# A change to a kernel

A Trainium2 kernel in raw Bass. Each change is traced through the code before it is run; then its result is given, and at the end why.

## The inputs

From the reference program:

~~~python
kernel_name = 'mk_sandwich_d1_jaxref_r4_a9de32'
_drawn_inputs = setup_inputs
def setup_inputs(seed: int=0):
    np.random.seed(seed)
    _w = jnp.asarray
    def _L0_attn_setup():
        import jax, jax.numpy as jnp
        import numpy as np
        B, S, D, H = (2, 512, 512, 16)
        HD = D // H
        SCALE = 1.0 / np.sqrt(D).astype(np.float32)
        key = jax.random.key(seed)
        k1, k2, k3 = jax.random.split(key, 3)
        x = jax.random.normal(k1, (B, S, D), dtype=jnp.float32)
        W_qkv = jax.random.normal(k2, (3 * D, D), dtype=jnp.float32) * (1.0 / np.sqrt(D))
        W_proj = jax.random.normal(k3, (D, D), dtype=jnp.float32) * (1.0 / np.sqrt(D))
        return {'x': x, 'W_qkv': W_qkv, 'W_proj': W_proj}
    _L0_attn_in = _L0_attn_setup()
    def _L0_ffn_setup():
        import jax, jax.numpy as jnp
        import numpy as np
        B, S, D = (2, 512, 512)
        MOE_D = 352
        E = 16
        K = 6
        ALPHA = 0.001
        def _moe_forward(x, gate_w, w_gate, w_up, w_down):
            b, s, d = x.shape
            T = b * s
            h = x.reshape(T, d)
            logits = h @ gate_w.T
            scores = jax.nn.softmax(logits.astype(jnp.float32), axis=-1)
            topk_w, topk_idx = jax.lax.top_k(scores, K)
            cw = jnp.zeros((T, E), jnp.float32)
            cw = cw.at[jnp.arange(T)[:, None], topk_idx].add(topk_w)
            y = jnp.zeros((T, d), x.dtype)
            for e in range(E):
                g = h @ w_gate[e].T
                u = h @ w_up[e].T
                out = jax.nn.silu(g) * u @ w_down[e].T
                y = y + cw[:, e:e + 1].astype(x.dtype) * out
            counts = jnp.sum(jax.nn.one_hot(topk_idx.reshape(b, s * K), E, dtype=jnp.float32), axis=1)
            ce = counts * (E / (s * K))
            scores_bse = scores.reshape(b, s, E)
            aux = jnp.mean(jnp.sum(ce * scores_bse.mean(axis=1), axis=1)) * ALPHA
            return (y.reshape(b, s, d), aux)
        key = jax.random.key(seed)
        ks = jax.random.split(key, 5)
        sd = 1.0 / np.sqrt(D)
        sm = 1.0 / np.sqrt(MOE_D)
        return {'x': jax.random.normal(ks[0], (B, S, D), jnp.float32), 'gate_w': jax.random.normal(ks[1], (E, D), jnp.float32) * sd, 'w_gate': jax.random.normal(ks[2], (E, MOE_D, D), jnp.float32) * sd, 'w_up': jax.random.normal(ks[3], (E, MOE_D, D), jnp.float32) * sd, 'w_down': jax.random.normal(ks[4], (E, D, MOE_D), jnp.float32) * sm}
    _L0_ffn_in = _L0_ffn_setup()
    _d = {'L0_attn_x': _L0_attn_in['x'], 'L0_attn_W_qkv': _L0_attn_in['W_qkv'], 'L0_attn_W_proj': _L0_attn_in['W_proj'], 'L0_ffn_gate_w': _L0_ffn_in['gate_w'], 'L0_ffn_w_gate': _L0_ffn_in['w_gate'], 'L0_ffn_w_up': _L0_ffn_in['w_up'], 'L0_ffn_w_down': _L0_ffn_in['w_down']}
    _x0 = _d['L0_attn_x']
    _d['L0_attn_x'] = jax.random.normal(jax.random.fold_in(jax.random.key(seed), 1), (1, 2048, 512), dtype=_x0.dtype)
    del _x0
    return _d
def setup_inputs(seed=0):
    import zlib
    import numpy as np
    out = dict(_drawn_inputs(seed))
    spreads = {}
    factors = {}
    for name, (base, spread) in spreads.items():
        noise = np.random.default_rng([zlib.crc32(name.encode()), seed]).standard_normal(out[name].shape)
        drawn = base * np.exp(spread * noise) if base else spread * noise
        out[name] = jnp.asarray(drawn.astype(out[name].dtype))
    for name, factor in factors.items():
        out[name] = (out[name] * factor).astype(out[name].dtype)
    return out
~~~

## The kernel

This version passes the check below. Parts that the changes do not touch are left out, as marked.

~~~python
from contextlib import ExitStack
import numpy as np
import concourse.bass as bass
from concourse import mybir
F32 = mybir.dt.float32
F32R = mybir.dt.float32r
ALU = mybir.AluOpType
ACT = mybir.ActivationFunctionType
AX_X = mybir.AxisListType.X
P = 128
T, D, H = 2048, 512, 16
HD = D // H
# ... lines 13 to 15 left out
NB = 512
NTB = T // NB
# ... lines 18 to 21 left out
VW = 2 * HD + 1
# ... lines 23 to 33 left out
assert F % GROUP == 0 and E * F % (2 * P) == 0 and D == NB
def stepped(eng, first, loops, unroll, total, step):
    for t in range(first):
        step(t, t)
    with eng.Fori(0, loops) as i:
        for k in range(unroll):
            step(i * unroll + (first + k), first + k)
    for t in range(first + loops * unroll, total):
        step(t, t)
def at_first(t):
    return isinstance(t, int) and t == 0
def inside(t, offset, total):
    return not isinstance(t, int) or 0 <= t + offset < total
# ... lines 47 to 58 left out
QA = 12
NPC_A = sum(1 for qb, _ in PIECES if qb < QA)
# ... lines 61 to 75 left out
def piece_keys(n):
    qb, kb = PIECES[n]
    return qb, kb, kb * NB, min((kb + 1) * NB, (qb + 1) * P)
# ... lines 79 to 97 left out
def embed_qkv(nc, ctx, space, x_dram, wqkv_dram, rows, v_all, ident, ln_consts, qk_dram, multi, stack1, early_landed,
              head0_max_landed, parked, masks):
    sb = lambda n, s, d: space.enter_context(nc.sbuf_tensor(n, s, d))
    pb = lambda n, s: space.enter_context(nc.psum_tensor(n, s, F32))
    spent = [place for places in parked for place in places]
    def sem(n):
        spent.append(ctx.enter_context(nc.semaphore(n)))
        return spent[-1]
# ... lines 106 to 124 left out
    vp = pb("e_vp", [P, 2, NB])
    qp = pb("e_qp", [P, 2, NB])
# ... lines 127 to 148 left out
    def sync_part(sp):
# ... lines 150 to 156 left out
        def tile(t, k):
# ... lines 158 to 160 left out
            chunk = (KC - 1 if isinstance(t, int) else k - 4) if k in QK_LOADS_AT else None
            if chunk is not None and inside(t, -2, 4):
                cols = slice((t - 2) * D, (t - 1) * D) if isinstance(t, int) else bass.ds((t - k) * P, D)
# ... lines 164 to 169 left out
        def park(n, k, q, f, tb):
# ... lines 171 to 174 left out
            for part, src in enumerate((qk_hi, qk_lo)):
                sp.dma_start(qk_dram[2 * which + part, row:row + P, tb * NB:(tb + 1) * NB],
# ... lines 177 to 183 left out
    def pool_part(pool):
# ... lines 185 to 191 left out
        nc.gpsimd.memset(f32(v_all[:, :, :, 2 * HD:VW]), 1.0).then_inc(ones_set, 1)
# ... lines 193 to 199 left out
        def split(q, chunk):
            done = wqk_hi_count[0] = wqk_hi_count[0] + 1
# ... lines 202 to 204 left out
            pool.wait_ge(wqk_hi_done, done)
# ... lines 206 to 208 left out
        def step(t, k):
            inverse_deviation(t, k)
            if isinstance(t, int) and t >= NT - KC:
# ... lines 212 to 238 left out
    def act_part(act):
        for v in range(VPIECES):
            act.wait_ge(wv_landed[v], 16)
            nc.scalar.activation(w_hi[v], w_raw[:, :, 2 * D + v * PIECE:2 * D + (v + 1) * PIECE],
                                 ACT.Copy).then_inc(wv_hi_done, 1)
            if v == 0:
                act.wait_ge(tp_ready, 1)
                nc.scalar.activation(xt_hi[:, 0], tp[:, 0], ACT.Copy).then_inc(xt_hi_done, 1)
        act.wait_ge(ones_set, 1)
        def high_parts(t, k):
            if inside(t, 0, NT) and not at_first(t):
# ... lines 250 to 253 left out
                nc.scalar.activation(xt_hi[:, k % 2], tp[:, k % 2], ACT.Copy).then_inc(xt_hi_done, 1)
            if inside(t, -1, NT):
                act.wait_ge(v_ready, t)
                nc.scalar.activation(v_all[:, :, bass.ds(t - 1, 1), 0:HD].rearrange("p h a c -> p (h a) c"),
                                     vp[:, (k - 1) % 2, :].rearrange("p (h c) -> p h c", h=H),
                                     ACT.Copy).then_inc(v_hi_done, 1)
        stepped(act, 4, 2, 4, NT + 1, high_parts)
        def unit_high(n, k, q, f, tb):
# ... lines 262 to 264 left out
            nc.scalar.activation(qk_hi[n % QK_RING], qp[:, k, :], ACT.Copy).then_inc(unit_hi_done, 1)
        qk_units(unit_high)
    def dve_part(dve):
# ... lines 268 to 287 left out
        def low_parts(t, k):
# ... lines 289 to 297 left out
            if inside(t, -1, NT):
                dve.wait_ge(v_hi_done, t)
                v_tile = v_all[:, :, bass.ds(t - 1, 1), :].rearrange("p h a c -> p (h a) c")
                nc.vector.tensor_tensor(v_tile[:, :, HD:2 * HD],
                                        vp[:, (k - 1) % 2, :].rearrange("p (h c) -> p h c", h=H),
# ... lines 303 to 315 left out
        def unit_low(n, k, q, f, tb):
# ... lines 317 to 319 left out
            for i in head0_pieces(n):
                piece(i)
# ... lines 322 to 326 left out
        def piece(i):
            qb, kb, k0, k1 = piece_keys(i)
            dve.wait_ge(piece_ready, i + 1)
            nc.vector.reduce_max(part_max[:, qb, kb:kb + 1], vp[:, i % 2, 0:k1 - k0], AX_X).then_inc(piece_done, 1)
# ... lines 331 to 335 left out
            dst, n = (max_a, QA) if part == "a" else (max_b, NT - QA)
            dve.wait_ge(max_turned, 1 if part == "a" else 2)
            nc.vector.tensor_scalar(dst, tp[0:n, 0, 0, :], -1.0, None, ALU.mult).then_inc(max_out, 1)
        dve.wait_ge(tp_ready, NT)
        nc.vector.memset(part_max, LOWEST).then_inc(maxima_cleared, 1)
        dve.wait_ge(maxima_cleared, 1)
        qk_units(unit_low)
    def pe_part(pe):
        pe.wait_ge(ident_made, 2)
        def transpose_tile(t, k):
            pe.wait_ge(xn_ready, t + 1)
            if inside(t, -2, NT):
                pe.wait_ge(xt_lo_done, t - 1)
            for c in range(KC):
                last = nc.tensor.transpose(tp[:, k % 2, c, :], xn[:, k % 2, c * P:(c + 1) * P], ident[:])
            last.then_inc(tp_ready, 1)
        def values(t, k):
            if inside(t, 1, NT) and not at_first(t):
                transpose_tile(t + 1, k + 1)
            pe.wait_ge(xt_lo_done, t + 1)
            if inside(t, -2, NT):
                pe.wait_ge(v_lo_done, t - 1)
            for v in range(VPIECES):
                if at_first(t):
                    pe.wait_ge(wv_lo_done, v + 1)
                    if v == 1:
                        transpose_tile(1, 1)
                last = three_passes(nc, vp[:, k % 2, v * PIECE:(v + 1) * PIECE],
                                    lambda c: (xt_hi[:, k % 2, c], xt_lo[:, k % 2, c], w_hi[v][:, c], w_lo[v][:, c]), KC)
            last.then_inc(v_ready, 1)
        transpose_tile(0, 0)
        stepped(pe, 4, 2, 4, NT, values)
        def unit(n, k, q, f, tb):
            if n == 0:
                for slot in range(2):
                    pe.wait_ge(xT_copied[slot], 32 * NT // 2)
            pe.wait_ge(wqk_lo_done, KC + q)
            if n >= 2:
                pe.wait_ge(unit_lo_done, n - 1)
            cols, toks = slice(f * P, (f + 1) * P), slice(tb * NB, (tb + 1) * NB)
            pieces = list(head0_pieces(n - 1))
            for c in range(KC):
                last = three_passes(nc, qp[:, k, :],
                                    lambda c: (w_hi[slot_of(q)][:, c, cols], w_lo[slot_of(q)][:, c, cols],
                                               xT_hi[:, c, toks], xT_lo[:, c, toks]), KC, (c,))
                if c == KC - 1:
                    last.then_inc(unit_ready, 1)
                for i in pieces[c:c + 1]:
                    piece(i)
                if c == 1:
                    for part in head0_turned_at(n - 1):
                        turn_maxima(part)
        def piece(i):
            qb, kb, k0, k1 = piece_keys(i)
            if i == 0:
                pe.wait_ge(early_landed[0], 16 * KQ_LOADS)
                pe.wait_ge(v_lo_done, NT)
                pe.wait_ge(masks_step, MASK_STEPS)
            if i >= 2:
                pe.wait_ge(piece_done, i - 1)
            diagonal = k1 == (qb + 1) * P
            last = nc.tensor.matmul(vp[:, i % 2, 0:k1 - k0], multi[0:K_ROWS, 1, qb * P:(qb + 1) * P],
                                    multi[0:K_ROWS, 0, k0:k1], start=True, stop=not diagonal)
            if diagonal:
                last = nc.tensor.matmul(vp[:, i % 2, k1 - k0 - P:k1 - k0], masks["ident_r"][:], masks["mask_q"][:],
                                        start=False, stop=True)
            last.then_inc(piece_ready, 1)
        def turn_maxima(part):
            lo, hi = (0, QA) if part == "a" else (QA, NT)
            pe.wait_ge(row_max_done, 1 if part == "a" else 2)
            if part == "a":
                pe.wait_ge(xt_lo_done, NT)
            else:
                pe.wait_ge(max_out, 1)
            nc.tensor.transpose(tp[0:hi - lo, 0, 0, :], row_max[:, lo:hi], ident[:]).then_inc(max_turned, 1)
        qk_units(unit)
    return (sync_part, pool_part, act_part, dve_part, pe_part), (unit_ready, unit_lo_done, head0_ones), spent
S_TILES = [(j, kp, 2 * P * max(0, kp - 2 * j)) for j in range(NTB) for kp in range(2 * j + 2)]
NS = len(S_TILES)
J_FIRST = [next(t for t, s in enumerate(S_TILES) if s[0] == j) for j in range(NTB)]
J_LAST = [max(t for t, s in enumerate(S_TILES) if s[0] == j) for j in range(NTB)]
LAG = 4
RING = 5
PIECES_AT = (0, 0, 0, 0, 0, 3, 3, 3, 3, 3, 2, 3, 2, 3, 2, 3, 3, 3, 2, 2)
PIECES_AT_FIRST = (1, 1, 1, 2, 2, 3, 3, 3, 3, 2, 1, 2, 1, 2, 2, 2, 2, 2, 3, 2)
assert sum(PIECES_AT) == sum(PIECES_AT_FIRST) == NPC and NS == len(PIECES_AT) == len(PIECES_AT_FIRST) and NS % RING == 0
def pieces_at(t, first, last):
    table = PIECES_AT_FIRST if first else PIECES_AT
    return [] if last else list(range(sum(table[:t]), sum(table[:t + 1])))
def first_part_done(first):
    table = PIECES_AT_FIRST if first else PIECES_AT
# ... lines 427 to 435 stand in the diff
def hi_dve_tiles(h):
    return HI_DVE_LAST if isinstance(h, int) and h == H - 1 else HI_DVE
def lo_pool_tiles(h):
    return LO_POOL_LAST if isinstance(h, int) and h == H - 1 else LO_POOL
def whole_tiles(h):
    return WHOLE_LAST if isinstance(h, int) and h == H - 1 else WHOLE
def count_before(which, t):
    return sum(1 for s in which if s < t)
def attention(nc, ctx, rows, v_all, ident, qk_dram, multi, stack1, early_landed, head0_max_landed, parked, masks, flat, wproj_dram,
              wgate_dram, wproj_landed, units, spent):
    sb = lambda n, s, d: ctx.enter_context(nc.sbuf_tensor(n, s, d))
    pb = lambda n, s: ctx.enter_context(nc.psum_tensor(n, s, F32))
    sem = lambda n: ctx.enter_context(nc.semaphore(n))
    ks = [multi[:, 0, :], stack1[0][:, :]]
    qs = [multi[:, 1, :], stack1[1][:, :]]
    vs = [sb(f"v_head{p}", [P, NT, VW], F32R) for p in range(2)]
    prob = sb("prob", [P, RING, 2, NB], F32)
    prob_hi = sb("prob_hi", [P, RING, 2, NB], F32R)
    prob_lo = sb("prob_lo", [P, RING, 2, NB], F32R)
    o_sb = sb("o_sb", [VW, 2, NB], F32)
    ident_r, mask_q, mask_k = (masks[n] for n in ("ident_r", "mask_q", "mask_k"))
    part_max = sb("part_max", [P, NT, NTB], F32)
    row_max = sb("row_max", [P, NT], F32)
    max_rows = sb("max_rows", [QA, P], F32R)
    max_rows_b = sb("max_rows_b", [NT - QA, P], F32R)
    recip = sb("recip", [P, NTB, 1], F32)
    o_sum = sb("o_sum", [P, NTB, HD], F32)
    sp_ = pb("a_sp", [P, 2, 2, NB])
    mp = pb("a_mp", [P, 2, NB])
    op = pb("a_op", [P, NB])
    shared = pb("a_shared", [P, NB])
    maxima_cleared = sem("a_maxima_cleared")
    kq_near_landed, kq_far_landed = [[sem(f"a_kq_{n}_landed{p}") for p in range(2)] for n in ("near", "far")]
    v_landed = [sem(f"a_v_landed{p}") for p in range(2)]
    max_a_landed = [sem(f"a_max_a_landed{p}") for p in range(2)]
    max_b_landed = [sem(f"a_max_b_landed{p}") for p in range(2)]
    piece_ready, piece_done = sem("a_piece_ready"), sem("a_piece_done")
    row_max_a, row_max_b = sem("a_row_max_a"), sem("a_row_max_b")
    max_a_out, max_b_out = sem("a_max_a_out"), sem("a_max_b_out")
# ... lines 475 to 481 stand in the diff
        head(0, 0, 0, True, False)
        with eng.Fori(0, (H - 2) // 2) as i:
            head(i * 2 + 1, 1, i, False, False)
            head(i * 2 + 2, 0, i + 1, False, False)
        head(H - 1, 1, (H - 1) // 2, False, True)
    def wait_hi(eng, h, t):
        tiles = hi_dve_tiles(h)
        if t in tiles:
            eng.wait_ge(hi_dve, h * len(HI_DVE) + (count_before(tiles, t) + 1))
        else:
            eng.wait_ge(hi_act, h * (NS - len(HI_DVE | WHOLE)) + (t - count_before(tiles | whole_tiles(h), t) + 1))
    def wait_lo(eng, h, t):
        tiles = lo_pool_tiles(h)
        if t in tiles:
            eng.wait_ge(lo_pool, h * len(LO_POOL) + (count_before(tiles, t) + 1))
        else:
            eng.wait_ge(lo_dve, h * (NS - len(LO_POOL | WHOLE)) + (t - count_before(tiles | whole_tiles(h), t) + 1))
    def sync_part(sp):
        def load_head(h, p):
            for cols, landed in ((slice(0, Q_NEAR * P), kq_near_landed[p]), (slice(Q_NEAR * P, T), kq_far_landed[p])):
                for dst, parts in ((ks[p], (2, 3, 2)), (qs[p], (0, 0, 1))):
                    for n, part in enumerate(parts):
                        sp.dma_start(f32(dst[n * HD:(n + 1) * HD, cols]),
                                     qk_dram[part, bass.ds(h * HD, HD), cols]).then_inc(landed, 16)
        def load_v(h, p):
            sp.dma_start(f32(vs[p][:]), f32(v_all[:, bass.ds(h, 1), :, :]).rearrange("p a t c -> p (a t) c")
                         ).then_inc(v_landed[p], 16)
        def send_max_a(p):
            sp.dma_start(f32(qs[p][ROW_MAX:ROW_MAX + 1, 0:QA * P]).rearrange("a (t q) -> a t q", t=QA),
                         f32(max_rows[:, :])).then_inc(max_a_landed[p], 16)
        def send_max_b(p):
            sp.dma_start(f32(qs[p][ROW_MAX:ROW_MAX + 1, QA * P:T]).rearrange("a (t q) -> a t q", t=NT - QA),
                         f32(max_rows_b[:, :])).then_inc(max_b_landed[p], 16)
        assert [s.num for s in spent] == list(range(spent[0].num, spent[0].num + len(spent)))
        sp.wait_ge(units[0], QK_UNITS)
        sp.wait_ge(head0_max_landed, 32)
        load_v(0, 0)
        def head(h, p, visit, first, last):
            if not last:
                if not first:
                    sp.wait_ge(scores_ready, h * NS)
                    load_head(h + 1, 1 - p)
                    sp.wait_ge(pv_done, h * NS)
                load_v(h + 1, 1 - p)
                if first:
                    for places, quarters in zip(parked, (1, 1, 2)):
                        for place in places:
                            sp.wait_ge(place, 32 * PIECE_UNITS // QK_RING * quarters)
            if last:
                sp.wait_ge(scores_ready, h * NS)
                load_projection(sp, flat, wproj_dram, wgate_dram, wproj_landed)
            if not first:
                sp.wait_ge(max_b_out, h)
                send_max_b(p)
            if not last:
                sp.wait_ge(max_a_out, h + 1)
                send_max_a(1 - p)
            if first:
                sp.wait_ge(pv_done, NS // 2)
                sp.wait_ge(out_stored, 1)
                sp.sem_clear(range(spent[0].num, spent[-1].num + 1))
        heads(sp, head)
    def pool_part(pool):
        def store_out(h, g, j):
            pool.wait_ge(out_read, g + 1)
            pool.wait_ge(recip_done, g + 1)
            if isinstance(g, int) and g == 0:
                for place in parked[2]:
                    pool.wait_ge(place, 32 * PIECE_UNITS // QK_RING * 2)
            nc.gpsimd.tensor_tensor(rows[:, NTB * j:NTB * (j + 1), bass.ds(h * HD, HD)], o_sum[:],
                                    recip[:].to_broadcast([P, NTB, HD]), ALU.mult
                                    ).then_inc(out_stored, 1)
        def head(h, p, visit, first, last):
            for t, (j, kp, c0) in enumerate(S_TILES):
                if t in lo_pool_tiles(h):
                    pool.wait_ge(prob_ready, h * NS + (t + 1))
                    wait_hi(pool, h, t)
                    nc.gpsimd.tensor_tensor(prob_lo[:, t % RING, :, c0:NB], prob[:, t % RING, :, c0:NB],
                                            f32(prob_hi[:, t % RING, :, c0:NB]), ALU.subtract).then_inc(lo_pool, 1)
                what = SHARED_AT.get(t)
                if what == NTB - 1 and not first:
                    store_out(h - 1, h * NTB - 1, NTB - 1)
                if what in range(NTB - 1):
                    store_out(h, h * NTB + what, what)
# ... lines 566 to 576 stand in the diff
                act.wait_ge(prob_ready, h * NS + (t + 1))
                nc.scalar.activation(prob_hi[:, t % RING, :, c0:NB], prob[:, t % RING, :, c0:NB],
                                     ACT.Copy).then_inc(hi_act, 1)
        def head(h, p, visit, first, last):
            for t, (j, kp, c0) in enumerate(S_TILES):
                if t == J_LAST[-1] + LAG - NS and not first:
                    copy_out(h * NTB - 1, NTB - 1, h * NS)
                for jj in range(NTB - 1):
                    if t == J_LAST[jj] + LAG:
                        copy_out(h * NTB + jj, jj, h * NS + (J_LAST[jj] + 1))
                act.wait_ge(scores_ready, h * NS + (t + 1))
                if not (first and t < RING):
                    act.wait_ge(pv_done, h * NS + (t + 1 - RING))
                nc.scalar.activation(prob[:, t % RING, :, c0:NB], sp_[:, t % 2, :, c0:NB], ACT.Exp,
# ... lines 591 to 597 stand in the diff
        def piece(h, n):
            qb, kb = PIECES[n]
            width = min(NB, (qb + 1) * P - kb * NB)
            dve.wait_ge(piece_ready, (h - 1) * NPC + (n + 1))
            nc.vector.reduce_max(part_max[:, qb, kb:kb + 1], mp[:, n % 2, 0:width], AX_X).then_inc(piece_done, 1)
        def row_maxima(h, part):
            tiles, count, done = ((slice(0, QA), NPC_A, row_max_a) if part == "a" else
                                  (slice(QA, NT), NPC, row_max_b))
            dve.wait_ge(piece_done, (h - 1) * NPC + count)
            nc.vector.tensor_reduce(row_max[:, tiles], part_max[:, tiles, :], AX_X, ALU.max).then_inc(done, 1)
        def maxima_out(h, part):
            dst, done = (max_rows, max_a_out) if part == "a" else (max_rows_b, max_b_out)
            dve.wait_ge(max_turned, (h - 1) * 2 + (1 if part == "a" else 2))
            nc.vector.tensor_scalar(dst[:, :], shared[0:dst.shape[0], 0:P], -1.0, None, ALU.mult).then_inc(done, 1)
        def read_out(g):
            dve.wait_ge(out_turned, g + 1)
            turned = shared[:, 0:NTB * FW].rearrange("p (a c) -> p a c", c=FW)
            if not (isinstance(g, int) and g == 0):
                dve.wait_ge(out_stored, g)
# ... lines 617 to 622 stand in the diff
                dve.wait_ge(prob_ready, h * NS + (t + 1))
                nc.vector.tensor_copy(prob_hi[:, t % RING, :, c0:NB], prob[:, t % RING, :, c0:NB]).then_inc(hi_dve, 1)
        def low_part(h, t):
            if t in lo_pool_tiles(h) | whole_tiles(h):
                return
            c0 = S_TILES[t][2]
            wait_hi(dve, h, t)
            nc.vector.tensor_tensor(prob_lo[:, t % RING, :, c0:NB], prob[:, t % RING, :, c0:NB],
                                    f32(prob_hi[:, t % RING, :, c0:NB]), ALU.subtract).then_inc(lo_dve, 1)
        def head(h, p, visit, first, last):
            for t, (j, kp, c0) in enumerate(S_TILES):
                if t == 0 and not first:
                    row_maxima(h, "b")
                if t == first_part_done(first) and not last:
                    row_maxima(h + 1, "a")
                pieces = pieces_at(t, first, last)
                for n in pieces[:1]:
                    piece(h + 1, n)
                if t >= 1:
# ... lines 642 to 648 stand in the diff
                elif not first:
                    low_part(h - 1, NS - 1)
                for n in pieces[3:]:
                    piece(h + 1, n)
                what = SHARED_AT.get(t)
                if what == "max_b" and not first:
                    maxima_out(h, "b")
                if what == "max_a" and not last:
                    maxima_out(h + 1, "a")
                if what == NTB - 1 and not first:
                    read_out(h * NTB - 1)
                if what in range(NTB - 1):
                    read_out(h * NTB + what)
        heads(dve, head)
        high_part(H - 1, NS - 1)
        low_part(H - 1, NS - 1)
        return lambda: read_out(H * NTB - 1)
    def pe_part(pe):
        def piece(h, p, n, loads):
            qb, kb = PIECES[n]
            k0, k1 = kb * NB, min((kb + 1) * NB, (qb + 1) * P)
            if n == NPC_NEAR and loads is not None:
                pe.wait_ge(kq_far_landed[p], loads * (16 * KQ_LOADS))
            if not (isinstance(h, int) and h == 1 and n < 2):
                pe.wait_ge(piece_done, (h - 1) * NPC + (n - 1))
            diagonal = k1 == (qb + 1) * P
            last = nc.tensor.matmul(mp[:, n % 2, 0:k1 - k0], qs[p][0:K_ROWS, qb * P:(qb + 1) * P],
                                    ks[p][0:K_ROWS, k0:k1], start=True, stop=not diagonal)
            if diagonal:
                last = nc.tensor.matmul(mp[:, n % 2, k1 - k0 - P:k1 - k0], ident_r[:], mask_q[:],
                                        start=False, stop=True)
            last.then_inc(piece_ready, 1)
        def turn_maxima(h, part):
            tiles, done = (slice(0, QA), row_max_a) if part == "a" else (slice(QA, NT), row_max_b)
            pe.wait_ge(done, h)
            nc.tensor.transpose(shared[0:tiles.stop - tiles.start, 0:P], row_max[:, tiles], ident[:]
# ... lines 685 to 690 stand in the diff
            last.then_inc(out_turned, 1)
        def times_v(h, p, t, parts=(0, 1)):
# ... lines 693 to 698 stand in the diff
                for b in parts:
                    cols = slice(c0 + (P if b and kp >= 2 * j else 0), NB)
                    last = nc.tensor.matmul(op[0:VW, cols], f32(vs[p][:, 2 * kp + b, :]), prob[:, t % RING, b, cols],
                                            start=t == J_FIRST[j] and b == 0, stop=t == J_LAST[j] and b == 1)
                if parts[-1] == 1:
                    last.then_inc(pv_done, 1)
                return
            for part in parts:
                (wait_hi, wait_lo)[part](pe, h, t)
                for b in range(2):
                    cols = slice(c0 + (P if b and kp >= 2 * j else 0), NB)
                    last = nc.tensor.matmul(op[0:VW, cols], vs[p][:, 2 * kp + b, :],
                                            (prob_hi, prob_lo)[part][:, t % RING, b, cols],
                                            start=t == J_FIRST[j] and part == b == 0,
                                            stop=t == J_LAST[j] and part == b == 1)
            if parts[-1] == 1:
                last.then_inc(pv_done, 1)
        def scores(h, p, t):
            j, kp, c0 = S_TILES[t]
            if not (isinstance(h, int) and h == 0 and t < 2):
                pe.wait_ge(prob_ready, h * NS + (t - 1))
            for b in range(2):
                kb = 2 * kp + b
                diagonal = kp >= 2 * j
                skipped = P if diagonal and b and not (isinstance(h, int) and h == 0) else 0
                first = c0 + skipped
                last = nc.tensor.matmul(sp_[:, t % 2, b, first:NB], ks[p][0:ROW_MAX + 1, kb * P:(kb + 1) * P],
                                        qs[p][0:ROW_MAX + 1, j * NB + first:(j + 1) * NB], start=True, stop=not diagonal)
                if diagonal:
                    mask = mask_k[:, :] if b and not skipped else mask_k[:, P:2 * P]
                    last = nc.tensor.matmul(sp_[:, t % 2, b, first:first + mask.shape[1]], ident_r[:], mask,
                                            start=False, stop=True)
            last.then_inc(scores_ready, 1)
        def head(h, p, visit, first, last):
            for t, (j, kp, c0) in enumerate(S_TILES):
                if t == J_FIRST[NTB - 1] and not first:
                    pe.wait_ge(max_b_landed[p], (visit + p) * 16)
                pieces = pieces_at(t, first, last)
                if t == LAG:
                    pe.wait_ge(v_landed[p], visit * 16 + 16)
                if t == 0:
                    if first:
                        pe.wait_ge(head0_max_landed, 32)
                        pe.wait_ge(units[2], 2)
                    else:
                        pe.wait_ge(max_a_landed[p], (visit + p) * 16)
                scores(h, p, t)
                if pieces and pieces[0] == 0:
                    if first:
                        pe.wait_ge(early_landed[1], 16 * KQ_LOADS)
                        pe.wait_ge(units[1], QK_UNITS)
                    else:
                        pe.wait_ge(kq_near_landed[1 - p], (visit + p) * (16 * KQ_LOADS))
                loads = None if first else visit + p
                for part, ahead in ((0, pieces[:1]), (1, pieces[1:2])):
                    for n in ahead:
                        piece(h + 1, 1 - p, n, loads)
                    if t >= LAG:
                        times_v(h, p, t - LAG, (part,))
                    elif not first:
                        times_v(h - 1, 1 - p, NS - LAG + t, (part,))
                for n in pieces[2:]:
                    piece(h + 1, 1 - p, n, loads)
                what = SHARED_AT.get(t)
                if what == "max_b" and not first:
                    pe.wait_ge(out_read, h * NTB - 1)
                    turn_maxima(h, "b")
                if what == NTB - 1 and not first:
                    pe.wait_ge(max_b_out, h)
                    turn_out(h * NTB - 1, NTB - 1)
                if what == 0:
                    if not first:
                        pe.wait_ge(out_read, h * NTB)
                    turn_out(h * NTB, 0)
                if what == 1:
                    pe.wait_ge(out_read, h * NTB + 1)
                    turn_out(h * NTB + 1, 1)
                if what == "max_a" and not last:
                    pe.wait_ge(out_read, h * NTB + 2)
                    turn_maxima(h + 1, "a")
# ... lines 779 to 785 left out
        times_v(H - 1, (H - 1) % 2, NS - LAG, (0,))
        def last_values():
            times_v(H - 1, (H - 1) % 2, NS - LAG, (1,))
            for t in range(NS - LAG + 1, NS):
                times_v(H - 1, (H - 1) % 2, t)
        def last_turn():
            pe.wait_ge(out_read, H * NTB - 1)
            turn_out(H * NTB - 1, NTB - 1)
        return last_values, last_turn
    return (sync_part, pool_part, act_part, dve_part, pe_part), (prob_ready, pv_done, out_stored)
# ... lines 796 to 863 left out
ID_RING, AHEAD = 12, 4
# ... lines 865 to 887 left out
def layer_stage(nc, embed, attend, attended, x_dram, wproj_landed, w_dram, h_dram, acc_dram, list_dram, chosen_dram, out_dram, rows, flat, ident, ln_consts):
    with ExitStack() as ctx:
        sb = lambda n, s, d: ctx.enter_context(nc.sbuf_tensor(n, s, d))
        pb = lambda n, s: ctx.enter_context(nc.psum_tensor(n, s, F32))
        sem = lambda n: ctx.enter_context(nc.semaphore(n))
# ... lines 893 to 939 left out
        at_ps2 = pb("p_at_ps", [P, 2, NB])
        ht_ps = pb("p_ht_ps", [P, NB])
        prj = pb("p_prj", [P, 2, NB])
        logit_ps = pb("p_logit_ps", [P, NB])
        rank_ps = pb("p_rank_ps", [P, NB])
        list_ps = pb("p_list_ps", [P, NB])
# ... lines 946 to 980 left out
        prob_ready, pv_done, rows_stored = attended
# ... lines 982 to 1023 left out
        def _(sp):
            embed[0](sp)
            attend[0](sp)
            sp.wait_ge(pv_done, (H - 1) * NS + 1)
            for s in range(4):
                sp.dma_start(x_in[:, s, :], x_dram[s]).then_inc(x_landed[s], 16)
            sp.wait_ge(pv_done, H * NS)
# ... lines 1031 to 1082 left out
            for b in range(STAGED, BLOCKS):
                if b >= FORCED and b + AHEAD < BLOCKS:
                    done = b + AHEAD - ID_RING
                    if done >= FORCED:
                        for t in range(FIRST[done], FIRST[done + 1]):
# ... lines 1088 to 1110 left out
        def _(pool):
# ... lines 1112 to 1116 left out
            pool.wait_ge(pv_done, H * NS)
# ... lines 1118 to 1226 left out
        def _(act):
            def attention_high(t):
# ... lines 1229 to 1231 left out
                nc.scalar.activation(p_at_hi[:, t % 2].rearrange("p c q -> p (c q)"), at_ps2[:, t % 2, :],
                                     ACT.Copy).then_inc(p_at_hi_done, 1)
# ... lines 1234 to 1236 left out
            nc.scalar.activation(p_w_hi[:, 0], w_proj[:, 0, :], ACT.Copy).then_inc(p_w_hi_done, 1)
            attention_high(0)
            for c in range(1, KC):
                nc.scalar.activation(p_w_hi[:, c], w_proj[:, c, :], ACT.Copy).then_inc(p_w_hi_done, 1)
            last_output()
            def static_split(b, i):
                a, z = W_PARTS[i]
                act.wait_ge(wexp_landed, 16 * (b + 1))
                nc.scalar.activation(w_hi[b][:, a:z], w_raw[0][:, a:z], ACT.Copy).then_inc(wexp_hi_done, 1)
# ... lines 1246 to 1268 left out
            def copy_normal(s):
# ... lines 1270 to 1272 left out
                nc.scalar.activation(ht[:, s % 2].rearrange("p c q -> p (c q)"), ht_ps[:], ACT.Copy).then_inc(p_ht_copied, 1)
            def copy_logits(b):
# ... lines 1275 to 1278 left out
                nc.scalar.activation(turned_in[:, 0:(hi - lo) * P], logit_ps[0:E, 0:(hi - lo) * P],
                                     ACT.Copy).then_inc(logits_copied, 1)
# ... lines 1281 to 1320 left out
            nc.scalar.activation(half[:], list_ps[:, 0:NO_SLOT], ACT.Copy, scale=0.5).then_inc(halved, 1)
# ... lines 1322 to 1327 left out
            def high_part(t):
# ... lines 1329 to 1331 left out
                nc.scalar.activation(ht_hi[:, t % 2].rearrange("p c q -> p (c q)"), ht_ps[:], ACT.Copy).then_inc(ht_hi_done, 1)
# ... lines 1333 to 1337 left out
            def hidden_high(t):
# ... lines 1339 to 1341 left out
                nc.scalar.activation(at_hi[:, t % 2].rearrange("p c q -> p (c q)"), at_ps[:, 0:3 * P],
                                     ACT.Copy).then_inc(at_hi_done, 1)
            def weigh(t):
# ... lines 1345 to 1348 left out
                nc.scalar.activation(y_out[:, t % 4, :], yp[t % 2], ACT.Copy, scale=share[:, t % 4, 0:1]).then_inc(y_done, 1)
            def split(b, i):
# ... lines 1351 to 1353 left out
                nc.scalar.activation(w_hi[b % 2][:, a:z], raw_of(b)[:, a:z], ACT.Copy).then_inc(w_hi_done, 1)
# ... lines 1355 to 1369 left out
            for q in range(NT // 4):
# ... lines 1371 to 1375 left out
                nc.scalar.activation(minus[:, t], act_sum[:, t], ACT.Copy, scale=-1.0 / D).then_inc(act_var, 1)
# ... lines 1377 to 1379 left out
                nc.scalar.activation(veps[:, t], act_square[:, t], ACT.Copy, scale=1.0 / D, bias=EPS).then_inc(act_var, 1)
# ... lines 1381 to 1629 left out
        def _(pe):
            embed[4](pe)
            last_values, last_turn = attend[4](pe)
            def turn_attention(t):
                if t == 0:
                    pe.wait_ge(prob_ready, H * NS)
                if t % NTB == 0:
                    pe.wait_ge(rows_stored, (H - 1) * NTB + t // NTB + 1)
# ... lines 1638 to 1826 left out
def build_layer(nc, x, wqkv, wproj, wgate, wexp, out):
# ... lines 1828 to 1834 left out
    with ExitStack() as ctx:
# ... lines 1836 to 1844 left out
        with ExitStack() as early:
            v_all = early.enter_context(nc.sbuf_tensor("v_all", [P, H, NT, VW], F32R))
# ... lines 1847 to 1879 left out
~~~

## The check

Each version is built for the chip and then run in the instruction-level simulator with its race detector on. The run must end, and the outputs must be finite and agree with the reference within bounds. A version can fail by a data race, a semaphore race, a deadlock, NaN or inf, wrong values, a read of memory that it has not written, or a refusal by the build. The simulator fills memory that was never written with NaN and refuses most reads of bytes that still belong to an earlier tile.

## Change 1, to the kernel above

~~~diff
--- before.py
+++ after.py
@@ -427,9 +427,9 @@
     return next(t for t in range(NS) if sum(table[:t]) >= NPC_A)
 SHARED_AT = {3: "max_b", 6: 3, 9: 0, 15: 1, 16: "max_a", 18: 2}
 FW = VW + 1
-WHOLE, WHOLE_LAST = {10}, {7, 17, 18}
+WHOLE, WHOLE_LAST = {10, 18}, {7, 17, 18}
 HI_DVE, HI_DVE_LAST = {2, 3}, {1, 2, 3, 4, 5, 8, 9, 11, 13, 15, 19}
-LO_POOL, LO_POOL_LAST = set(range(NS)) - {0, 1, 2, 18, 19} - WHOLE, {0}
+LO_POOL, LO_POOL_LAST = set(range(NS)) - {0, 1, 2} - WHOLE, {0}
 def load_projection(sp, flat, wproj_dram, wgate_dram, landed):
     for src, at, n in ((wproj_dram, 0, KC * D), (wgate_dram, KC * D, KC * E)):
         sp.dma_start(flat[:, at:at + n].rearrange("p (k n) -> p k n", k=KC), src).then_inc(landed, 16)
@@ -475,7 +475,7 @@
     scores_ready, prob_ready = sem("a_scores_ready"), sem("a_prob_ready")
     hi_act, hi_dve = sem("a_hi_act"), sem("a_hi_dve")
     lo_dve, lo_pool = sem("a_lo_dve"), sem("a_lo_pool")
-    pv_done, out_copied = sem("a_pv_done"), sem("a_out_copied")
+    pv_done, out_copied, right_copied = sem("a_pv_done"), sem("a_out_copied"), sem("a_right_copied")
     max_turned, out_turned, out_stored = sem("a_max_turned"), sem("a_out_turned"), sem("a_out_stored")
     out_read, recip_done = sem("a_out_read"), sem("a_recip_done")
     def heads(eng, head):
@@ -566,11 +566,11 @@
         heads(pool, head)
         return lambda: store_out(H - 1, H * NTB - 1, NTB - 1)
     def act_part(act):
-        def copy_out(g, j, done):
+        def copy_out(g, j, done, width=NB // 2):
             act.wait_ge(pv_done, done)
             if not (isinstance(g, int) and g < 2):
                 act.wait_ge(out_turned, g - 1)
-            nc.scalar.activation(o_sb[:, j % 2, :], op[0:VW, :], ACT.Copy).then_inc(out_copied, 1)
+            nc.scalar.activation(o_sb[:, j % 2, 0:width], op[0:VW, 0:width], ACT.Copy).then_inc(out_copied, 1)
         def high_part(h, t):
             if t not in hi_dve_tiles(h) | whole_tiles(h):
                 c0 = S_TILES[t][2]
@@ -591,7 +591,7 @@
                                      scale=SCALE).then_inc(prob_ready, 1)
                 high_part(h, t)
         heads(act, head)
-        return lambda: copy_out(H * NTB - 1, NTB - 1, H * NS)
+        return lambda: copy_out(H * NTB - 1, NTB - 1, H * NS, NB)
     def dve_part(dve):
         nc.vector.memset(part_max[:], LOWEST).then_inc(maxima_cleared, 1)
         dve.wait_ge(maxima_cleared, 1)
@@ -617,6 +617,11 @@
             nc.vector.reciprocal(recip[:], turned[:, :, 2 * HD:VW]).then_inc(recip_done, 1)
             nc.vector.tensor_reduce(o_sum[:], turned[:, :, 0:2 * HD].rearrange("p a (s c) -> p a c s", s=2), AX_X, ALU.add
                                     ).then_inc(out_read, 1)
+        def copy_right(g, j, done):
+            dve.wait_ge(pv_done, done)
+            if not (isinstance(g, int) and g < 2):
+                dve.wait_ge(out_turned, g - 1)
+            nc.vector.tensor_copy(o_sb[:, j % 2, NB // 2:NB], op[0:VW, NB // 2:NB]).then_inc(right_copied, 1)
         def high_part(h, t):
             if t in hi_dve_tiles(h):
                 c0 = S_TILES[t][2]
@@ -642,7 +647,14 @@
                     high_part(h, t - 1)
                 elif not first:
                     high_part(h - 1, NS - 1)
-                for n in pieces[1:3]:
+                for n in pieces[1:2]:
+                    piece(h + 1, n)
+                if t == J_LAST[-1] + LAG - NS and not first:
+                    copy_right(h * NTB - 1, NTB - 1, h * NS)
+                for jj in range(NTB - 1):
+                    if t == J_LAST[jj] + LAG:
+                        copy_right(h * NTB + jj, jj, h * NS + (J_LAST[jj] + 1))
+                for n in pieces[2:3]:
                     piece(h + 1, n)
                 if t >= 1:
                     low_part(h, t - 1)
@@ -685,6 +697,8 @@
                                 ).then_inc(max_turned, 1)
         def turn_out(g, j):
             pe.wait_ge(out_copied, g + 1)
+            if not (isinstance(g, int) and g == H * NTB - 1):
+                pe.wait_ge(right_copied, g + 1)
             for q in range(NTB):
                 last = nc.tensor.transpose(shared[:, q * FW:q * FW + VW], o_sb[:, j % 2, q * P:(q + 1) * P],
                                            ident[0:VW, 0:VW])
@@ -693,6 +707,7 @@
             j, kp, c0 = S_TILES[t]
             if parts[0] == 0 and t == J_FIRST[j] and not (isinstance(h, int) and h == 0 and j == 0):
                 pe.wait_ge(out_copied, h * NTB + j)
+                pe.wait_ge(right_copied, h * NTB + j)
             if t in whole_tiles(h):
                 if parts[0] == 0:
                     pe.wait_ge(prob_ready, h * NS + (t + 1))
~~~

### Trace

1. The hunks, in order.
- Constants: `WHOLE` becomes {10, 18} and `LO_POOL` becomes {3..19} minus {10, 18}. Tile 18 turns whole and tile 19's low part moves to Pool. This touches the counts of `hi_act`, `lo_dve` and `lo_pool`.
- A new semaphore, `right_copied`.
- `copy_out` on ScalarE copies only columns 0:256 of `op` (one PSUM bank, [128, 512] fp32) into `o_sb`.
- The final `copy_out` keeps `width=NB`.
- New `copy_right` on VectorE copies `op[0:VW, 256:512]` into `o_sb[:, j % 2, 256:512]` and increments `right_copied`.
- The VectorE loop calls `copy_right` between `pieces[1:2]` and `pieces[2:3]`.
- `turn_out` waits on `right_copied`, except for g = 63.
- `times_v` waits on `right_copied` before the first matmul of a group.

2. Indices. `S_TILES` has 2+4+6+8 = 20 tiles, `J_FIRST` = [0, 2, 6, 12], `J_LAST` = [1, 5, 11, 19], `LAG` = 4. The copies run at t = 19+4-20 = 3 (g = 4h-1, done = 20h), t = 5 (g = 4h, done 20h+2), t = 9 (g = 4h+1, done 20h+6) and t = 15 (g = 4h+2, done 20h+12). Both engines use these same four places and values.

3. Do the part counts still agree? The new `LO_POOL` has 17-2 = 15 tiles, the old one had {3..17} minus {10} = 14.
- `lo_pool`: 15 per ordinary head, matching `h * len(LO_POOL)`.
- `lo_dve`: tiles 0, 1, 2 per ordinary head; `NS - len(LO_POOL | WHOLE)` = 20-17 = 3.
- `hi_act`: 20 - |{2, 3, 10, 18}| = 16 per head. For t = 19 the offset is 19-4+1 = 16, the last increment of the head.
- Inside the `Fori`, h is symbolic, so the ordinary sets apply. VectorE's `low_part(h - 1, 19)` at t = 0 now returns early, for h-1 = 14 as well; Pool does tile 19 of head 14 in its own loop.
- For h = 15, tile 19 is not in `LO_POOL_LAST` = {0}, so the trailing `low_part(H - 1, NS - 1)` does it. Its count is 45 + (19-3+1) = 62, and VectorE makes 20-1-3 = 16 low parts in head 15, which would give 61. Recount of `count_before({0, 7, 17, 18}, 19)`: it is 4, so the wait is 45+16 = 61. The counts agree.

4. Whole tile 18. `times_v(h - 1, 1 - p, 18)` runs at t = 2 of the next head and waits `prob_ready >= 20(h-1)+19`, the Exp of tile 18. It reads `prob` slot 3, columns from c0 = 256·(7-6) = 256, written by that Exp. The slot is rewritten by tile 3 of the next head after `pv_done >= 20h+3+1-5` = 20h-1, which is tile 18's increment. Operands are fp32 on both sides through `f32(vs[p]...)` and `prob`, and the accumulation flags are start False, stop False, right for a middle tile of group j = 3.

5. Pool on tile 19. It waits `prob_ready >= 20h+20` and `wait_hi`, then writes `prob_lo` slot 4. The earlier reader of that slot, `times_v` of tile 14, is covered because the Exp of tile 19 waited `pv_done >= 20h+15`. All operands are SBUF, so GPSIMD may run it. No `store_out` follows at t = 19, and the one at t = 18 depends on `turn_out` at TensorE's t = 18, which needs nothing from tile 19's low part. No cycle forms.

6. `right_copied` counts. Increment number g+1 belongs to output g: head 0 gives 1, 2, 3, head 1 at t = 3 gives 4 for g = 3, and head 15 ends with g = 62, total 63. `times_v` waits 4h+j, at most 63. `turn_out` waits g+1 and skips g = 63 through `last_turn`, where g is an int and ScalarE copies all 512 columns. A single engine increments the semaphore, so each value has one meaning.

7. Can `copy_right` block in a cycle?
- t = 5 needs `pv_done >= 20h+2`, from TensorE's `times_v` of tile 1 at its t = 5. Before part 1 TensorE issues `pieces[1]`, which waits for `piece_done` of the piece two back, done by VectorE at t = 4. Tile 1's low part came at VectorE's t = 2. VectorE's own `pieces[0]` and `pieces[1]` are issued by TensorE ahead of that `times_v` part.
- t = 9 needs tile 5, whose low part is Pool's; t = 15 needs tile 11, also Pool's. In head 15 these are VectorE's, done at t = 6 and t = 12, earlier than the copies.
- t = 3 needs tile 19 of the previous head, Pool's by step 5. In head 0 this call is skipped.
- `out_turned >= g-1`: for g = 4h at t = 5 this is the turn of 4h-2, at t = 18 of the previous head. For g = 4h+1 at t = 9 it is the turn at t = 6; for t = 15 the turn at t = 9; for t = 3 the turn at t = 15 before.
- TensorE's `turn_out(4h-1)` at t = 6 and `times_v` of tile 0 at t = 4 need the t = 3 copy, which needs only TensorE's t = 3.
Every wait points backwards, so no deadlock appears.

8. `o_sb`. The two engines write disjoint columns of SBUF. The transposes read after both semaphores, and both writers wait `out_turned >= g-1` before reusing slot `j % 2`. All 512 columns are written before the first read at g = 0.

9. The bank `op`. TensorE against each reader is ordered: readers wait `pv_done`, and the next group's first matmul waits both `out_copied` and `right_copied`. Are the two readers ordered against each other?
- For g = 0, ScalarE runs `act.wait_ge(pv_done, 2)` and reads `op[0:65, 0:256]`. VectorE runs `dve.wait_ge(pv_done, 2)` and reads `op[0:65, 256:512]`.
- `copy_right` has no wait on `out_copied`, and `copy_out` has none on `right_copied`.
- VectorE's earlier waits at t = 5 are `piece_ready` and, through `high_part(h, 4)`, nothing, as 4 is not in `HI_DVE`. Its `low_part` at t = 4 skips Pool's tile 3. None follows ScalarE's copy, which sits before the Exp of tile 5. The matching pieces are issued by TensorE before `pv_done` reaches 2.
- ScalarE's preceding instruction is `high_part(0, 4)`, which waits only on its own Exp, so nothing from VectorE orders it.
Both are released by the same increment. VW = 65 partitions cover quadrants 0, 1 and 2 for both reads, and `op` is 512 fp32, one 2 KiB bank. The Trainium skill, PSUM — Partial Sum Buffer, states that two engines on one bank and quadrant collide, a ScalarE read with a VectorE read included, and on disjoint columns too; it says to guard by bank, not by address. This is an unordered pair on one bank, first at head 0, t = 5, and again for every g up to 62.

10. Weighing. Counts, waits and written-before-read checks close in steps 3 to 8. The one fault is the missing order between `copy_out` and `copy_right` on bank `op`, absent on every schedule and first met at g = 0. The forecast is a PSUM bank conflict reported as a data race.

Verdict before the run: it fails with a data race (chance of passing: 10 in 100).

### Result

The version failed with a data race.

~~~text
PsumBankConflict: PSUM bank conflict (core 0): Activation READ(a_op) and the earlier DVE READ(a_op) both use PSUM bank 6, partitions 0-31, and nothing orders them: the earlier instruction is DVE instruction #175 and engine Activation is only synchronized with DVE instructions through #172.
Prior Instruction I-8493 : DVE TensorCopy wait:S[a_pv_done]>=2 out=[dt.float32@o_sb_set+256:[[1024, 65], [1, 256]]] in=[dt.float32@a_op_set+256:[[512, 65], [1, 256]]]  update:S[a_right_copied]++1
Current Instruction I-4673 : ACT Activation wait:S[a_pv_done]>=2 out=[dt.float32@o_sb_set:[[1024, 65], [1, 256]]] in=[dt.float32@a_op_set:[[512, 65], [1, 256]], 0, 1, 0] func=ActivationFunctionType.Copy  update:S[a_out_copied]++1
~~~

## Trying a fix

Step 9 found this fault. Activation's `copy_out` reads columns 0:256 and DVE instruction #175, `copy_right`, reads columns 256:512 of `a_op`, bank 6. Both wait only for `a_pv_done` >= 2, and Activation is synchronized only through DVE #172. One copy must wait for the other; `copy_right` has a partner for every output, so it can wait without an exception.

~~~diff
--- before.py
+++ after.py
@@ -620,4 +620,5 @@
         def copy_right(g, j, done):
             dve.wait_ge(pv_done, done)
+            dve.wait_ge(out_copied, g + 1)
             if not (isinstance(g, int) and g < 2):
                 dve.wait_ge(out_turned, g - 1)
~~~

The wait for `out_copied` at g + 1 puts each VectorE read after its ScalarE partner. The next ScalarE read follows through `times_v`, which waits for `right_copied` before the next group. The risk is a deadlock, but `copy_out` precedes the Exp of the same t on ScalarE and needs nothing that VectorE does after `copy_right`. Only ScalarE increments `out_copied`, so the count holds. A fault hidden behind this first report remains possible. Chance of passing: 88 in 100.

The patched version passed the check.

The pass confirms that the wait for `out_copied` at g + 1 orders the two reads, and that no deadlock or second fault in the simulator hid behind the report; the patched version was not run on a chip. The patch cures the fault. The column split stays, but the two copies of one output no longer overlap, which a shared bank and quadrants forbid in any case.

## Why change 1 failed

The deciding rule is in the Trainium skill, PSUM — Partial Sum Buffer: two engines on one bank and quadrant collide, read against read and at disjoint columns too. A chip is harmed whenever the copies overlap, with status 1004 and mostly wrong data for the readers (not run on a chip). Before the change, `copy_out` was the only reader of `op`, ordered against TensorE by `pv_done` and `out_copied`.

The trace in hindsight. Step 9 decided it. Step 3 first gave "45 + (19-3+1) = 62" for the `lo_dve` wait; `count_before({0, 7, 17, 18}, 19)` is 4, so the value is 61, as the same step then corrected. Step 4 gives tile 18 "c0 = 256·(7-6) = 256", which is false and was not corrected: tile 18 has j = 3 and kp = 6, so its c0 is 256·(6-6) = 0, and 256 belongs to tile 19. The Exp and `times_v` take the same c0 from `S_TILES`, so the conclusion of step 4 stands. Step 7 says that the piece two back is done "by VectorE at t = 4", which holds for head 0 only: in heads 1 to 14 `PIECES_AT` has no piece at t = 4, and that piece is done at t = 19 of the head before, so the wait still points backwards; head 15 issues no pieces. The patched version keeps the new `WHOLE`, `LO_POOL` and `right_copied` waits and ran to the end, which agrees with the conclusions of steps 3 to 8.

To carry over. When a PSUM evacuation is split by columns between ScalarE and VectorE, check whether both halves lie in one bank and quadrant; if so, the two copies must be ordered, for example by a wait of one on the other's semaphore, even though both only read.
